# A change to a kernel

A Trainium2 kernel in raw Bass. Each change is traced through the code before it is run; then its result is given, and at the end why.

## The inputs

From the reference program:

~~~python
kernel_name = 'mk_gnn_preln_d1_gnn_r8_425aab'
_drawn_inputs = setup_inputs
def setup_inputs(seed: int=0):
    np.random.seed(seed)
    _w = jnp.asarray
    def _rec_inputs():
        import jax
        import jax.numpy as jnp
        _gk = jax.random.key(seed)
        x = -0.000202 + 1 * jax.random.normal(jax.random.fold_in(_gk, 1), (12500, 128), jnp.float32)
        _s = jax.random.randint(jax.random.fold_in(_gk, 2), (100000,), 0, 12500, jnp.int32)
        _d = jax.random.randint(jax.random.fold_in(_gk, 3), (100000,), 0, 12500, jnp.int32)
        _loop = jnp.arange(12500, dtype=jnp.int32)
        src = jnp.concatenate([_s, _d, _loop])
        dst = jnp.concatenate([_d, _s, _loop])
        _o = jnp.argsort(dst, stable=True)
        src = src[_o]
        dst = dst[_o]
        edge_attr_16 = 0.000254156 + 0.999948 * jax.random.normal(jax.random.fold_in(_gk, 11), (212500, 16), jnp.float32)
        return (x, src, dst, edge_attr_16)
    x, src, dst, edge_attr_16 = _rec_inputs()
    def _L0_gnn_setup():
        import jax, jax.numpy as jnp
        import numpy as np
        N, E = (6250, 100000)
        D, ED, L = (128, 16, 3)
        key = jax.random.key(seed)
        ks = jax.random.split(key, 16)
        inp = {'x': jax.random.normal(ks[0], (N, D), jnp.float32), 'edge_index': jax.random.randint(ks[1], (2, E), 0, N, jnp.int64), 'edge_attr': jax.random.normal(ks[2], (E, ED), jnp.float32), 'enc_w': jax.random.normal(ks[3], (D, D), jnp.float32) / np.sqrt(D), 'enc_b': jnp.zeros((D,), jnp.float32), 'edge_w': jax.random.normal(ks[4], (L, ED, D), jnp.float32) / np.sqrt(ED), 'edge_b': jnp.zeros((L, D), jnp.float32), 'mlp_w1': jax.random.normal(ks[5], (L, D, 2 * D), jnp.float32) / np.sqrt(D), 'mlp_b1': jnp.zeros((L, 2 * D), jnp.float32), 'mlp_w2': jax.random.normal(ks[6], (L, 2 * D, D), jnp.float32) / np.sqrt(2 * D), 'mlp_b2': jnp.zeros((L, D), jnp.float32), 'eps': jnp.zeros((L,), jnp.float32), 'out_w': jax.random.normal(ks[7], (D * (L + 1), D), jnp.float32) / np.sqrt(D * (L + 1)), 'out_b': jnp.zeros((D,), jnp.float32)}
        return inp
    _L0_gnn_all = _L0_gnn_setup()
    _L0_gnn_in = {k: v for k, v in _L0_gnn_all.items() if k in ('enc_w', 'enc_b', 'edge_w', 'edge_b', 'mlp_w1', 'mlp_b1', 'mlp_w2', 'mlp_b2', 'eps', 'out_w', 'out_b')}
    del _L0_gnn_all
    return {'x': x, 'src': src, 'dst': dst, 'edge_attr_16': edge_attr_16, 'L0_gnn_enc_w': _L0_gnn_in['enc_w'], 'L0_gnn_enc_b': _L0_gnn_in['enc_b'], 'L0_gnn_edge_w': _L0_gnn_in['edge_w'], 'L0_gnn_edge_b': _L0_gnn_in['edge_b'], 'L0_gnn_mlp_w1': _L0_gnn_in['mlp_w1'], 'L0_gnn_mlp_b1': _L0_gnn_in['mlp_b1'], 'L0_gnn_mlp_w2': _L0_gnn_in['mlp_w2'], 'L0_gnn_mlp_b2': _L0_gnn_in['mlp_b2'], 'L0_gnn_eps': _L0_gnn_in['eps'], 'L0_gnn_out_w': _L0_gnn_in['out_w'], 'L0_gnn_out_b': _L0_gnn_in['out_b']}
def setup_inputs(seed=0):
    import zlib
    import numpy as np
    out = dict(_drawn_inputs(seed))
    spreads = {'L0_gnn_enc_b': (0.0, 0.1),
     'L0_gnn_edge_b': (0.0, 0.1),
     'L0_gnn_mlp_b1': (0.0, 0.1),
     'L0_gnn_mlp_b2': (0.0, 0.1),
     'L0_gnn_eps': (0.0, 0.1),
     'L0_gnn_out_b': (0.0, 0.1)}
    factors = {}
    for name, (base, spread) in spreads.items():
        noise = np.random.default_rng([zlib.crc32(name.encode()), seed]).standard_normal(out[name].shape)
        drawn = base * np.exp(spread * noise) if base else spread * noise
        out[name] = jnp.asarray(drawn.astype(out[name].dtype))
    for name, factor in factors.items():
        out[name] = (out[name] * factor).astype(out[name].dtype)
    return out
~~~

## The kernel

This version passes the check below. Parts that the changes do not touch are left out, as marked.

~~~python
import concourse.bass as bass
from concourse import mybir
from contextlib import ExitStack
P = 128
D = 128
KE = 16
WIN = 64
TG = 4
EP = P
HB = 8
RING = 16
UT = 4
UC = UT * P
XP = 20
# ... lines 15 to 23 stand in the diff
               eps, out_w, out_b, out, edges, nodes):
    f32, i32 = mybir.dt.float32, mybir.dt.int32
    ALU, ACT, AX = mybir.AluOpType, mybir.ActivationFunctionType, mybir.AxisListType
    NT = x_t.shape[1] // D
    NP = NT * P
    NI = NT // UT
    ND = (-(-nodes // P) - LAST) // UT
    NU = ND + 1
    NR = ND * UT + LAST
    NTR = -(-edges // EP)
    NG = -(-NTR // TG)
    GL = NTR - (NG - 1) * TG
    NFULL = (NG - 1) // RING
    REST = NG - NFULL * RING
    NTE = src_t.shape[1]
# ... lines 39 to 45 stand in the diff
    parts = [0, FIRST] + list(range(XP, NT + 1, XP))
    NPARTS = len(parts) - 1
    assert NT % XP == 0 and FIRST % UT == 0 and FIRST < XP and XP % UT == 0 and HC == 2 and NI > 8
    assert ND * UT + LAST == -(-nodes // P) and NB == -(-NG // HB) and NGP <= P * GR and NI <= NBU
    h_table = [nc.dram_tensor(f"h_table{u}", (NR * P, D), f32).ap() for u in range(2)]
    h_units = [h[0:ND * UC, :].rearrange("(i p j) d -> p i (j d)", p=P, j=UT) for h in h_table]
    h_last = [h[ND * UC:NR * P, :].rearrange("(p j) d -> p (j d)", j=LAST) for h in h_table]
    spans_dram = nc.dram_tensor("spans", (2, NGP), i32).ap()
    ctx = ExitStack()
    with ctx:
        def sb(name, shape, dt=f32):
            return ctx.enter_context(nc.sbuf_tensor(name, shape, dt))
        def sem(name):
            return ctx.enter_context(nc.semaphore(name))
        def sems(name, n):
            return [sem(f"{name}{i}") for i in range(n)]
        out_acc = sb("out_acc", [P, NT, D])
        agg_t = sb("agg_t", [P, NP + WIN])
        rows = sb("rows", [P, RING, TG, D])
# ... lines 65 to 70 stand in the diff
        span = sb("span", [NGP // GR, GR])
        spans_i = sb("spans_i", [NGP // GR, 2, GR], i32)
        base_row = sb("base_row", [1, NGP], i32)
# ... lines 74 to 86 left out
        iota = sb("iota", [P, WIN])
        iota_far = sb("iota_far", [P, WIN])
# ... lines 89 to 91 left out
        edgew = sb("edgew", [KA, L, TG * D])
# ... lines 93 to 97 left out
        outb = sb("outb", [P, D])
# ... lines 99 to 109 left out
        hid = sb("hid", [P, HC, UC])
        h_t = sb("h_t", [P, UC])
        h_n = sb("h_n", [P, UT, D])
# ... lines 113 to 115 left out
        early = rows[:, 8:12, :, :].rearrange("p r t d -> p (r t d)")
        dst_n = early[0:NGP // GR, 0:GR * TG * EP].bitcast(i32).rearrange("c (g e) -> c g e", g=GR)
        below = early[0:1, 0:NB * ND].rearrange("a (b i) -> a b i", i=ND)
        dst_i = rows[:, 12:16, :, :].rearrange("p r t d -> p (r t d)")[0:EP, 0:NTE].bitcast(i32)
        hot_flat = onehot[:, :, :, :].rearrange("p r t w -> p (r t w)")
# ... lines 121 to 133 stand in the diff
        s_x = sems("s_x", NPARTS)
        s_dst = sem("s_dst")
        s_dst_t = sem("s_dst_t")
# ... lines 137 to 140 left out
        s_zeroed = sem("s_zeroed")
        s_step = sem("s_step")
        s_eps = sem("s_eps")
        s_ready = sem("s_ready")
# ... lines 145 to 155 left out
        edge_bias = sem("edge_bias")
# ... lines 157 to 160 left out
        o0_added = sem("o0_added")
# ... lines 162 to 168 left out
        rows_ready = sem("rows_ready")
        seeded = sem("seeded")
        o_added = sem("o_added")
        stored = sem("stored")
        p_stored = sems("p_stored", 4)
        s_w = sem("s_w")
        idx_in = sem("idx_in")
        idx_late = sem("idx_late")
# ... lines 177 to 183 stand in the diff
        f_next, f_idx, f_attr, f_rows, f_got, f_e, f_hot, f_sum, f_msg, f_agg, f_add, f_shift, f_all = (
            sem(n) for n in ("f_next", "f_idx", "f_attr", "f_rows", "f_got", "f_e", "f_hot", "f_sum", "f_msg",
                             "f_agg", "f_add", "f_shift", "f_all"))
        s_out = sem("s_out")
# ... lines 188 to 197 left out
        def wait_apart(eng, s, n):
            eng.wait_ge(s, n)
            eng.sem_inc(s_passed[eng.engine], 1)
        def part_ahead(i):
            return (i + 7) // (XP // UT) + 1, (i + 7) % (XP // UT)
        def by_act(i):
            part, u = part_ahead(i)
            return u in (1, 2, 3) if part < NPARTS else i % 2 == 1
        def wait_copied(eng, i):
            alike = sum(by_act(j) == by_act(i) for j in range(i + 1))
            eng.wait_ge(p_copied_a if by_act(i) else p_copied_v, alike)
        def load_extra(eng):
            eng.wait_ge(s_ready, 1)
            return eng.value_load(extra[0:1, 0:1], min_val=0, max_val=NP // WIN + 1)
        def far_passes(eng, n, one_pass, after=None, before=None):
            with eng.If(n > 0):
                if before:
                    before()
                with eng.Fori(0, n):
                    one_pass()
                if after:
                    after()
        def load_unit(eng, hb):
            return eng.value_load(unit_at[0:1, bass.ds(hb, 1)], min_val=0, max_val=ND)
        def unit_before(unit):
            return nc.s_assert_within(unit - 1, 0, ND - 1, skip_runtime_bounds_check_because=(
                "the table holds 1 to ND or 0, and 0 is branched around"))
        def real_tiles(body, k):
            return GL if isinstance(body, int) and k == REST - 1 else TG
        def uses_of_slot(slot):
            return NFULL + (slot < REST)
        def uses_of_half(half):
            return NFULL + (REST > half * HB)
        def load_left(eng):
            return eng.value_load(unit_at[0:1, NBU:NBU + 1], min_val=0, max_val=ND)
        def nodes_left(eng, first, node_body, before=None):
            with eng.If(first < ND):
                if before:
                    before()
                with eng.Fori(first, ND) as i:
                    node_body(i)
        def load_x(eng, part):
            t = slice(parts[part], parts[part + 1])
            eng.dma_start(out_acc[:, t, :], x_t[:, t.start * D:t.stop * D].rearrange("p (t d) -> p t d", d=D))\
               .then_inc(s_x[part], 16)
        @block.sync
        def _(sp):
            for i in range(NI):
                wait_copied(sp, i)
                made = p_rows[i % 4].rearrange("p t d -> p (t d)")
                if i < ND:
                    sp.dma_start(h_units[0][:, i, :], made).then_inc(p_stored[i % 4], 16)
                else:
                    sp.dma_start(h_last[0], made[:, 0:LAST * D]).then_inc(p_stored[i % 4], 16)
# ... lines 252 to 258 stand in the diff
                    sp.dma_start(edgew[j * KE:(j + 1) * KE, :, cols], edge_w.rearrange("l k n -> k l n"))\
                      .then_inc(s_edgew, 16)
                    sp.dma_start(edgew[KA - 1:KA, :, cols], edge_b.rearrange("(a l) n -> a l n", a=1))\
                      .then_inc(s_edgew, 16)
                if i == 14:
                    sp.dma_start(encb[:, :], enc_b).then_inc(s_par, 16)
                    sp.dma_start(encb_row, enc_b.rearrange("d a -> a d")).then_inc(s_par, 16)
                    sp.dma_start(b1s[:, :], b1).then_inc(s_par, 16)
                    sp.dma_start(b2s[:, :], b2).then_inc(s_par, 16)
                if i == 16:
# ... lines 269 to 304 stand in the diff
            g.sem_inc(stored, 16)
            g.memset(ident[:, :], 0.0).then_inc(s_const, 1)
            g.iota(iota_i[:, :], pattern=[[1, WIN]], base=0, channel_multiplier=0).then_inc(s_const, 1)
            g.iota(ends_i[:, :], pattern=[[UC, ND]], base=UC, channel_multiplier=0).then_inc(s_const, 1)
            g.iota(block_i[:, :], pattern=[[1, NB]], base=0, channel_multiplier=0).then_inc(s_const, 1)
            g.memset(eps1[:, L:L + 1], 0.0).then_inc(s_const, 1)
            g.memset(lneps[:, :], 1e-5).then_inc(s_const, 1)
            g.memset(agg_t[:, NP:NP + WIN], 0.0).then_inc(s_const, 1)
# ... lines 313 to 315 left out
            g.affine_select(out=ident[:, :], in_=ident[:, :], compare_op=ALU.not_equal, fill=1.0, base=0,
                            pattern=[[-1, P]], channel_multiplier=1).then_inc(s_const, 1)
# ... lines 318 to 323 stand in the diff
                if i >= 4:
                    g.wait_ge(p_turn, i - 3)
                for j in range(1, UT):
                    t = i * UT + j
# ... lines 328 to 335 stand in the diff
                if l:
                    g.wait_ge(stored, l * NU * 16 + 16)
                def far_pass():
# ... lines 339 to 345 stand in the diff
                for group in range(NG):
                    slot = group % RING
                    if l == 0 and group == 0:
# ... lines 349 to 363 stand in the diff
            for s in (hid_ready, h_ready):
                act.sem_inc(s, N0)
            for part in range(NPARTS):
                load_x(act, part)
                if part == 1:
# ... lines 369 to 371 left out
            def roots(part):
                t = slice(parts[part], parts[part + 1])
                act.wait_ge(s_var, part + 1)
                nc.scalar.activation(std[:, t], var[:, t], ACT.Sqrt, bias=lneps[:, 0:1], scale=1.0 / D)\
                  .then_inc(s_std, 1)
            def normalise(i):
                if i * UT in parts:
                    act.wait_ge(s_norm, parts.index(i * UT) + 1)
# ... lines 380 to 397 left out
            for i in range(NI):
                keep_turned(i)
                part, u = part_ahead(i)
# ... lines 401 to 409 left out
            for i in range(NI):
# ... lines 411 to 426 left out
                tiles = UT if i < ND else LAST
                real = slice(i * UC, i * UC + tiles * P)
                seed = dict(func=ACT.Identity, bias=encb1[:, 0:1], scale=eps1[:, 0:1])
                last = nc.scalar.activation(by_tile(agg_t[:, real], tiles),
                                            enc_ps[i % 2][:, 0:tiles * P].rearrange("d (j p) -> d j p", j=tiles),
                                            **seed)
                if real.stop < (i + 1) * UC:
                    last = nc.scalar.activation(agg_t[:, real.stop:NP], enc_ps[i % 2][:, tiles * P:UC], **seed)
                last.then_inc(seeded0, 1)
# ... lines 436 to 442 stand in the diff
                act.dma_start(w2s[:, :, :], w2[l, :, :].rearrange("(c p) n -> p c n", p=D))\
                   .then_inc(s_w, 16)
            for l in range(L):
                load_weights(l)
                def relu_z(i, cols=UC):
                    n = i + l * NU
                    for c, ps in enumerate((zh_ps, zt_ps)):
                        wait_apart(act, z_done, n * HC + (c + 1 + N0))
# ... lines 451 to 453 left out
                def relu_h(i, cols=UC):
                    n = i + l * NU
                    act.wait_ge(h_done, n + (1 + N0))
                    act.wait_ge(o_done, n + N0)
# ... lines 458 to 500 stand in the diff
            pe.sem_inc(agg_done, S0)
            for s in (z_done, h_done, tr_done, o_done):
                pe.sem_inc(s, N0)
            pe.wait_ge(s_const, N_CONST)
            def turn(i):
# ... lines 506 to 509 left out
                for j in range(UT):
                    last = nc.tensor.transpose(turn_ps[i % 2][:, j * P:(j + 1) * P], p_hn[i % 4][:, j, :], ident[:, :])
                last.then_inc(p_turn, 1)
            def h0_rows(i):
# ... lines 514 to 516 left out
                for j in range(UT):
                    cols = slice((i * UT + j) * P, (i * UT + j + 1) * P)
                    last = nc.tensor.matmul(h_ps[i % 2][:, j * D:(j + 1) * D], agg_t[:, cols], encw[:, :],
                                            start=True, stop=True)
                last.then_inc(p_h, 1)
            def h0_turned(i):
                if i >= 2:
                    pe.wait_ge(seeded0, i - 1)
                nc.tensor.matmul(enc_ps[i % 2][:, :], encw[:, :], agg_t[:, i * UC:(i + 1) * UC], start=True, stop=True)\
# ... lines 526 to 535 stand in the diff
            pe.wait_ge(s_enc, 16)
            for i in range(NI):
                if i + 1 < NI:
                    turn(i + 1)
# ... lines 540 to 558 stand in the diff
            for l in range(L):
# ... lines 560 to 569 stand in the diff
                    pe.wait_ge(o_added, n + N0)
                    nc.tensor.matmul(zh_ps[:, 0:cols], w1s[:, 0:D], moving, start=True, stop=True).then_inc(z_done, 1)
                    pe.wait_ge(rows_ready, (L - 1) * NU + N0 if l == L - 1 else n + N0)
                    nc.tensor.matmul(zt_ps[:, 0:cols], w1s[:, D:2 * D], moving, start=True, stop=True).then_inc(z_done, 1)
                def node_h(i, cols=UC):
                    n = l * NU + i
                    for c in range(HC):
                        pe.wait_ge(hid_ready, n * HC + (c + 1 + N0))
                        last = nc.tensor.matmul(zh_ps[:, 0:cols], w2s[:, c, :], hid[:, c, 0:cols], start=(c == 0),
                                                stop=(c == HC - 1))
                    last.then_inc(h_done, 1)
                def node_out(i, tiles=UT):
                    n = l * NU + i
                    cols = by_tile(h_t[:, 0:tiles * P], tiles)
                    pe.wait_ge(h_ready, n + (1 + N0))
                    if l < L - 1:
                        for j in range(tiles):
                            last = nc.tensor.transpose(zt_ps[:, j * P:(j + 1) * P], cols[:, j, :], ident[:, :])
                        last.then_inc(tr_done, 1)
                    for j in range(tiles):
                        last = nc.tensor.matmul(zh_ps[:, j * D:(j + 1) * D], cols[:, j, :], outw[:, l + 1, :],
                                                start=True, stop=True)
                    last.then_inc(o_done, 1)
                def node_body(i):
                    node_z(i)
# ... lines 595 to 635 stand in the diff
                node_z(ND, LAST * P)
                node_h(ND, LAST * P)
# ... lines 638 to 644 stand in the diff
            v = nc.vector
            step = [0]
            def own(ins):
                step[0] += 1
                ins.then_inc(s_step, 1)
                dve.wait_ge(s_step, step[0])
            dve.wait_ge(s_const, N_CONST)
            def tile_stats(part, first, n):
                if first == 0:
                    dve.wait_ge(s_x[part], 16)
                for t in range(parts[part] + first, parts[part] + first + n):
                    v.bn_stats(stats[:, t, :], out_acc[:, t, :]).then_inc(s_stats, 1)
            def variance(part):
                t = slice(parts[part], parts[part + 1])
                dve.wait_ge(s_stats, parts[part + 1])
# ... lines 660 to 731 left out
            for i in range(NI):
                if not by_act(i):
                    copy_rows(i)
                part, u = part_ahead(i)
# ... lines 736 to 749 left out
            own(v.tensor_scalar(eps1[:, :], eps1[:, :], 1.0, None, ALU.add))
            own(v.tensor_tensor(encb1[:, :], encb[:, :], eps1[:, 0:1], ALU.mult))
            dve.sem_inc(s_eps, 1)
            dve.wait_ge(s_edgew, 32 * TG)
# ... lines 754 to 771 stand in the diff
                                       numbers[0:EP, :].unsqueeze(1).broadcast_to([EP, tiles, WIN]),
                                       dst_rel[0:EP, bass.ds(g * TG, tiles)].unsqueeze(2).broadcast_to([EP, tiles, WIN]),
                                       ALU.is_equal)
            def load_base(table, g):
# ... lines 776 to 782 stand in the diff
            def far_pass():
                v.tensor_scalar(iota_far[:, :], iota_far[:, :], float(WIN), None, ALU.add).then_inc(f_shift, 1)
                v.tensor_scalar(far_row[:, :], far_row[:, :], float(WIN), float(NP), ALU.add, ALU.min)\
                 .then_inc(f_shift, 1)
# ... lines 787 to 799 stand in the diff
                v.tensor_copy(far_row[:, :], base_row[:, :]).then_inc(f_shift, 1)
# ... lines 801 to 808 stand in the diff
                dve.wait_ge(seeded, l * NU + N0)
                def node_take(i, tiles=UT):
                    n = l * NU + i
                    if l < L - 1:
                        dve.wait_ge(tr_done, n + (1 + N0))
                        dve.wait_ge(stored, n * 16 + 16)
                        v.tensor_copy(h_n[:, 0:tiles, :], zt_ps[:, 0:tiles * P].rearrange("p (t d) -> p t d", d=D))\
                         .then_inc(rows_ready, 1)
                        v.tensor_scalar(agg_t[:, bass.ds(i * UC, tiles * P)], h_t[:, 0:tiles * P],
                                        eps1[:, l + 1:l + 2], None, ALU.mult).then_inc(seeded, 1)
                    dve.wait_ge(o_done, n + (1 + N0))
# ... lines 820 to 853 stand in the diff
                node_take(ND, LAST)
def _node_order(n):
    import numpy as np
    units = (-(-n // P) - LAST) // UT
    tiles = -(-n // (P * XP)) * XP
    order = np.arange(tiles * P).reshape(tiles, P).T.copy()
    for first, count in [(i * UT, UT) for i in range(units)] + [(units * UT, LAST)]:
        order[:, first:first + count] = first * P + np.arange(P * count).reshape(P, count)
    return order
def kernel(x, src, dst, edge_attr_16, L0_gnn_enc_w, L0_gnn_enc_b, L0_gnn_edge_w, L0_gnn_edge_b, L0_gnn_mlp_w1,
# ... lines 864 to 867 left out
    x, src, dst, ea = (np.asarray(a) for a in (x, src, dst, edge_attr_16))
# ... lines 869 to 907 left out
~~~

## The check

Each version is built for the chip and then run in the instruction-level simulator with its race detector on. The run must end, and the outputs must be finite and agree with the reference within bounds. A version can fail by a data race, a semaphore race, a deadlock, NaN or inf, wrong values, a read of memory that it has not written, or a refusal by the build. The simulator fills memory that was never written with NaN and refuses most reads of bytes that still belong to an earlier tile. The race detector takes semaphore waits and drains, with what follows from them, as order. Queue order serves between TensorE's matmuls and transposes, except in the row-tile case below; on another engine it does not order a compute instruction's write after an earlier compute instruction's read, whatever the distance. It also counts as data races, when nothing orders them, two engines on one PSUM bank and 32-partition quadrant, reads included; two matmuls from different row tiles of one tiling mode into one bank and quadrant; and two Pool instructions in which different Q7 cores both read or both write the same 16 partitions, the cores being counted from each operand's start partition. A wait on an engine's compute instruction covers its earlier compute instructions. Most reads of SBUF or PSUM bytes last written under another tensor's name are refused, padding included.

## Change 1, to the kernel above

~~~diff
--- before.py
+++ after.py
@@ -15,9 +15,11 @@
 FIRST = 8
 LAST = 2
 EARLY = 64
-NE_PS = 3
+NE_PS = 4
 NA_PS = 2
-NHOT = 4
+AHEAD = 8
+BATCH = 4
+NHOT = 2 * BATCH
 S0 = 32
 N0 = 4
 def gnn_kernel(nc, x_t, src_t, dst_t, dst_g, ea_t, enc_w, enc_b, edge_w, edge_b, w1, b1, w2, b2,
@@ -39,7 +41,9 @@
     NGP = NTE // TG
     NB = NGP // HB
     NBU = NG // HB
+    NQ = NG // BATCH
     L = w1.shape[0]
+    assert REST == RING and NG % (2 * BATCH) == 0 and RING == 2 * AHEAD and AHEAD == HB == 2 * BATCH
     HC = w1.shape[2] // D
     GR = 4
     KA = TG * KE + 1
@@ -65,6 +69,7 @@
         attr = [sb(f"attr{i}", [KA, HB * EP]) for i in range(2)]
         idx = sb("idx", [P, NTE], i32)
         far_idx = sb("far_idx", [P, TG], i32)
+        far_attr = sb("far_attr", [KA, EP])
         onehot = sb("onehot", [P, NHOT, TG, WIN])
         dst_rel = sb("dst_rel", [P, NTE])
         lo = sb("lo", [NGP // GR, 2, GR])
@@ -121,13 +126,12 @@
         base_all = hot_flat[:, 0:NGP].bitcast(i32)
         stats = hot_flat[:, NGP:NGP + 6 * NT].rearrange("p (t s) -> p t s", s=6)
         bank = [ctx.enter_context(nc.psum_tensor(f"bank{i}", [P, 512], f32)) for i in range(8)]
-        e_ps = bank[0:NE_PS]
-        agg_ps = bank[NE_PS:NE_PS + NA_PS]
-        iota_ps = bank[5][:, 0:WIN]
+        e_ps = [bank[i] for i in (0, 1, 2, 5)]
+        agg_ps = bank[3:3 + NA_PS]
+        iota_ps = [ps[:, BATCH * WIN:(BATCH + 1) * WIN] for ps in agg_ps]
         zh_ps, zt_ps = bank[6], bank[7]
-        turn_ps, enc_ps, h_ps = bank[0:2], bank[2:4], bank[4:6]
-        o0_ps = [bank[i] for i in (6, 7, 0, 1)]
-        outb_ps = bank[4]
+        turn_ps, enc_ps, h_ps = bank[0:2], bank[3:5], bank[6:8]
+        o0_ps = bank[6:8]
         s_par = sem("s_par")
         s_enc = sem("s_enc")
         s_edgew = sem("s_edgew")
@@ -177,7 +181,8 @@
         attr_in = sems("attr_in", 2)
         gathered = sems("gathered", RING)
         e_done = sem("e_done")
-        summed = sem("summed")
+        placed = sem("placed")
+        hot_made = sem("hot_made")
         relued = sem("relued")
         agg_done = sem("agg_done")
         added = sem("added")
@@ -252,7 +257,7 @@
                 if i == 12:
                     sp.dma_start(idx[0:EP, 0:EARLY], src_t[:, 0:EARLY]).then_inc(idx_in, 16)
                 if i == 18:
-                    sp.wait_ge(s_zeroed, 3)
+                    sp.wait_ge(s_zeroed, 4)
                 if 0 <= i - (NI - TG - 2) < TG:
                     j = i - (NI - TG - 2)
                     cols = slice(j * D, (j + 1) * D)
@@ -269,36 +274,55 @@
                     sp.dma_start(eps1[:, 0:L], eps.partition_broadcast(P)).then_inc(s_par, 16)
                     sp.dma_start(outw[:, :, :], out_w.rearrange("(l k) n -> k l n", k=D)).then_inc(s_par, 16)
                     sp.dma_start(outb[:, :], out_b.partition_broadcast(P)).then_inc(s_par, 16)
+            def load_attr(body, half):
+                sp.dma_start(attr[half][0:KA - 1, :], ea_t[:, bass.ds((body * 2 + half) * (HB * EP), HB * EP)])\
+                  .then_inc(attr_in[half], 16)
+            load_attr(0, 0)
             sp.dma_start(dst_n, dst_g.rearrange("c (g e) -> c g e", g=GR)).then_inc(s_dst, 16)
             sp.dma_start(dst_i, dst_t).then_inc(s_dst_t, 16)
             sp.dma_start(idx[0:EP, EARLY:], src_t[:, EARLY:]).then_inc(idx_late, 16)
+            load_attr(0, 1)
+            n_far = load_extra(sp)
             for l in range(L):
                 def far_pass():
                     with sp.Fori(0, NG) as g:
                         take(sp, f_next, 1)
                         sp.dma_start(far_idx[0:EP, :], src_t[:, bass.ds(g * TG, TG)]).then_inc(f_idx, 16)
-                        sp.dma_start(attr[0][0:KA - 1, 0:EP], ea_t[:, bass.ds(g * EP, EP)]).then_inc(f_attr, 16)
-                def load_attr(body, half):
-                    sp.dma_start(attr[half][0:KA - 1, :], ea_t[:, bass.ds((body * 2 + half) * (HB * EP), HB * EP)])\
-                      .then_inc(attr_in[half], 16)
-                sp.wait_ge(e_done, l * NG + S0)
-                load_attr(0, 0)
-                load_attr(0, 1)
-                with nc.Fori(1, NFULL, engines=(mybir.EngineType.SP,), hint_back_edge=True) as c:
+                        sp.dma_start(far_attr[0:KA - 1, :], ea_t[:, bass.ds(g * EP, EP)]).then_inc(f_attr, 16)
+                def store(i):
+                    if l < L - 1:
+                        sp.wait_ge(rows_ready, i + (l * NU + 1 + N0))
+                        sp.dma_start(h_units[(l + 1) % 2][:, bass.ds(i, 1), :],
+                                     h_n[:, :, :].rearrange("p t d -> p (t d)").unsqueeze(1)).then_inc(stored, 16)
+                    else:
+                        sp.wait_ge(o_added, i + (l * NU + 1 + N0))
+                        sp.dma_start(out[:, bass.ds(i * (UT * D), UT * D)].rearrange("p (t d) -> p t d", d=D),
+                                     out_acc[:, bass.ds(i * UT, UT), :]).then_inc(s_out, 16)
+                def store_unit(hb):
+                    unit = load_unit(sp, hb)
+                    with sp.If(unit > 0):
+                        store(unit_before(unit))
+                with nc.Fori(1, NFULL + 1, engines=(mybir.EngineType.SP,), hint_back_edge=True) as c:
                     for half in range(2):
                         sp.wait_ge(e_done, c * RING + (l * NG + half * HB + S0 - HB))
                         load_attr(c, half)
-                for half in range(-(-REST // HB)):
-                    sp.wait_ge(e_done, NFULL * RING + l * NG + half * HB + S0 - HB)
-                    load_attr(NFULL, half)
-                far_passes(sp, load_extra(sp), far_pass)
-            with sp.Fori(0, ND) as i:
-                sp.wait_ge(o_added, i + ((L - 1) * NU + 1 + N0))
-                sp.dma_start(out[:, bass.ds(i * (UT * D), UT * D)].rearrange("p (t d) -> p t d", d=D),
-                             out_acc[:, bass.ds(i * UT, UT), :]).then_inc(s_out, 16)
+                        store_unit(c * 2 + (half - 2))
+                for half in range(2):
+                    if l < L - 1:
+                        sp.wait_ge(e_done, NFULL * RING + l * NG + half * HB + HB + S0)
+                        load_attr(0, half)
+                    store_unit(NFULL * 2 + half)
+                first = load_left(sp)
+                far_passes(sp, n_far, far_pass)
+                nodes_left(sp, first, store)
+                if l < L - 1:
+                    sp.wait_ge(rows_ready, ND + l * NU + (1 + N0))
+                    sp.dma_start(h_last[(l + 1) % 2], h_n[:, 0:LAST, :].rearrange("p t d -> p (t d)"))\
+                      .then_inc(stored, 16)
             sp.wait_ge(o_added, L * NU + N0)
             sp.dma_start(out[:, ND * UT * D:NR * D].rearrange("p (t d) -> p t d", d=D), out_acc[:, ND * UT:NR, :])\
               .then_inc(s_out, 16)
+            sp.wait_ge(stored, (L - 1) * NU * 16 + 16)
             sp.wait_ge(s_out, 16 * NU)
         @block.gpsimd
         def _(g):
@@ -318,6 +342,7 @@
             g.memset(edgew[:, :, :], 0.0).then_inc(s_zeroed, 1)
             for i in range(2):
                 g.memset(attr[i][:, :], 1.0).then_inc(s_zeroed, 1)
+            g.memset(far_attr[:, :], 1.0).then_inc(s_zeroed, 1)
             for i in range(NI):
                 if i * UT in parts:
                     g.wait_ge(s_norm, parts.index(i * UT) + 1)
@@ -328,8 +353,9 @@
                     last = g.tensor_scalar(p_hn[i % 4][:, j, :], out_acc[:, t, :], rstd[:, t:t + 1], nmr[:, t:t + 1],
                                            ALU.mult, ALU.add)
                 last.then_inc(p_norm_g, 1)
-            def gather(l, dst, index):
-                return g.indirect_dma_start(dst, None, h_table[l % 2], bass.IndirectOffsetOnAxis(ap=index, axis=0))
+            def gather(l, dst, index, op=ALU.bypass):
+                return g.indirect_dma_start(dst, None, h_table[l % 2], bass.IndirectOffsetOnAxis(ap=index, axis=0),
+                                            compute_op=op)
             for u in range(4):
                 g.wait_ge(p_stored[u], (NI + 3 - u) // 4 * 16)
             for l in range(L):
@@ -339,7 +365,7 @@
                     with g.Fori(0, NG):
                         take(g, f_idx, 16)
                         for j in range(TG):
-                            gather(l, rows[0:EP, 0, j, :], far_idx[0:EP, j:j + 1]).then_inc(f_rows, 16)
+                            gather(l, rows[0:EP, RING - 1, j, :], far_idx[0:EP, j:j + 1]).then_inc(f_rows, 16)
                         g.wait_ge(f_rows, 16 * TG)
                         g.inc_swdge_sem([f_rows], [16 * TG], mode="sub")
                         g.sem_inc(f_got, 1)
@@ -349,15 +375,12 @@
                         g.wait_ge(idx_in, 16)
                     if l == 0 and group == EARLY // TG:
                         g.wait_ge(idx_late, 16)
-                    if l == 0 and group == HB:
-                        g.wait_ge(s_ready, 1)
-                    if l or group >= RING:
-                        g.wait_ge(agg_done, l * NG + group + 1 + S0 - RING)
+                    g.wait_ge(placed, l * NG + group + 1 + S0)
                     tiles = min(TG, NTR - group * TG)
                     if tiles < TG:
                         g.inc_swdge_sem([gathered[slot]], [16 * (TG - tiles)], mode="add")
                     for t in range(group * TG, group * TG + tiles):
-                        gather(l, rows[0:EP, slot, t % TG, :], idx[0:EP, t:t + 1]).then_inc(gathered[slot], 16)
+                        gather(l, rows[0:EP, slot, t % TG, :], idx[0:EP, t:t + 1], ALU.add).then_inc(gathered[slot], 16)
                 far_passes(g, load_extra(g), far_pass)
         @block.scalar
         def _(act):
@@ -436,7 +459,8 @@
             def far_pass():
                 with act.Fori(0, NG):
                     take(act, f_sum, 1)
-                    nc.scalar.activation(rows[0:EP, 0, :, :], rows[0:EP, 0, :, :], ACT.Relu).then_inc(f_msg, 1)
+                    nc.scalar.activation(rows[0:EP, RING - 1, :, :], rows[0:EP, RING - 1, :, :], ACT.Relu)\
+                      .then_inc(f_msg, 1)
             n_far = load_extra(act)
             def load_weights(l):
                 act.dma_start(w1s[:, :], w1[l, :, :]).then_inc(s_w, 16)
@@ -458,43 +482,28 @@
                     wait_apart(act, seeded, (L - 1) * NU + N0 if l == L - 1 else n + N0)
                     nc.scalar.activation(h_t[:, 0:cols], zh_ps[:, 0:cols], ACT.Relu, bias=b2s[:, l:l + 1])\
                       .then_inc(h_ready, 1)
-                def store(i):
-                    n = i + l * NU
-                    act.wait_ge(rows_ready, n + (1 + N0))
-                    act.dma_start(h_units[(l + 1) % 2][:, bass.ds(i, 1), :],
-                                  h_n[:, :, :].rearrange("p t d -> p (t d)").unsqueeze(1)).then_inc(stored, 16)
-                def store_last():
-                    act.wait_ge(rows_ready, ND + l * NU + (1 + N0))
-                    act.dma_start(h_last[(l + 1) % 2], h_n[:, 0:LAST, :].rearrange("p t d -> p (t d)"))\
-                       .then_inc(stored, 16)
                 def node_body(i):
                     relu_z(i)
                     relu_h(i)
-                    if l < L - 1:
-                        store(i)
-                def edge_body(b, groups):
-                    for k in range(groups):
+                def edge_body(b):
+                    for k in range(RING):
                         half, kk = k // HB, k % HB
-                        if kk == 0 and groups - k >= HB:
+                        if kk == 0:
                             unit = load_unit(act, b * 2 + half)
-                        tiles = real_tiles(b, k)
-                        act.wait_ge(summed, b * RING + (l * NG + k + 1 + S0))
-                        part = rows[0:EP, k, 0:tiles, :]
+                        act.wait_ge(gathered[k], (b + (l * uses_of_slot(k) + 1)) * (16 * TG))
+                        part = rows[0:EP, k, 0:real_tiles(b, k), :]
                         nc.scalar.activation(part, part, ACT.Relu).then_inc(relued, 1)
-                        if kk in (2, 3, 5)[:3 if l < L - 1 else 2] and groups - half * HB >= HB:
+                        if kk in (3, 5):
                             with act.If(unit > 0):
-                                (relu_z if kk == 2 else relu_h if kk == 3 else store)(unit_before(unit))
+                                (relu_z if kk == 3 else relu_h)(unit_before(unit))
                 with nc.Fori(0, NFULL, engines=(mybir.EngineType.Activation,), hint_back_edge=True) as b:
-                    edge_body(b, RING)
-                edge_body(NFULL, REST)
+                    edge_body(b)
+                edge_body(NFULL)
                 first = load_left(act)
                 far_passes(act, n_far, far_pass)
                 nodes_left(act, first, node_body)
                 relu_z(ND, LAST * P)
                 relu_h(ND, LAST * P)
-                if l < L - 1:
-                    store_last()
-            act.wait_ge(stored, (L - 1) * NU * 16 + 16)
         @block.tensor
         def _(pe):
             pe.sem_inc(e_done, S0)
@@ -526,10 +535,10 @@
                   .then_inc(h0_enc, 1)
             def o0(i):
                 pe.wait_ge(h0_ready, i + 1)
-                if i >= 4:
-                    pe.wait_ge(o0_added, i - 3)
+                if i >= 2:
+                    pe.wait_ge(o0_added, i - 1)
                 for j in range(UT):
-                    last = nc.tensor.matmul(o0_ps[i % 4][:, j * D:(j + 1) * D], hid[:, i % 2, j * P:(j + 1) * P],
+                    last = nc.tensor.matmul(o0_ps[i % 2][:, j * D:(j + 1) * D], hid[:, i % 2, j * P:(j + 1) * P],
                                             outw[:, 0, :], start=True, stop=True)
                 last.then_inc(o0_done, 1)
             turn(0)
@@ -540,19 +549,30 @@
                 h0_rows(i)
             pe.wait_ge(p_kept, NI)
             pe.wait_ge(s_par, 16 * N_PAR)
+            def edge_terms(dst, cols, l, tiles=TG):
+                return nc.tensor.matmul(dst[0:EP, 0:tiles * D], cols, edgew[:, l, 0:tiles * D], start=True, stop=True)
+            def e_terms(l, b, k):
+                half, kk = k // HB, k % HB
+                if kk == 0:
+                    wait_apart(pe, attr_in[half], (b + (l * uses_of_half(half) + 1)) * 16)
+                pe.wait_ge(placed, b * RING + (l * NG + k + 1 - NE_PS + S0))
+                edge_terms(e_ps[k % NE_PS], attr[half][:, kk * EP:(kk + 1) * EP], l, real_tiles(b, k))\
+                    .then_inc(e_done, 1)
             h0_turned(0)
+            pe.wait_ge(edge_bias, 1)
+            wait_copied(pe, NI - 2)
+            wait_copied(pe, NI - 1)
             for i in range(NI):
                 if i + 1 < NI:
                     h0_turned(i + 1)
                 o0(i)
+                if i < AHEAD:
+                    e_terms(0, 0, i)
             pe.wait_ge(seeded0, NI)
             pe.wait_ge(o0_added, NI)
-            pe.wait_ge(edge_bias, 1)
-            def edge_terms(dst, cols, l, tiles=TG):
-                return nc.tensor.matmul(dst[0:EP, 0:tiles * D], cols, edgew[:, l, 0:tiles * D], start=True, stop=True)
             def window_sums(dst, slot, hot_slot, tiles=TG):
                 for j in range(tiles):
-                    last = nc.tensor.matmul(dst[:, 0:WIN], rows[0:EP, slot, j, :], onehot[0:EP, hot_slot, j, :],
+                    last = nc.tensor.matmul(dst, rows[0:EP, slot, j, :], onehot[0:EP, hot_slot, j, :],
                                             start=(j == 0), stop=(j == tiles - 1))
                 return last
             n_far = load_extra(pe)
@@ -560,10 +580,10 @@
                 def far_pass():
                     with pe.Fori(0, NG):
                         take(pe, f_attr, 16)
-                        edge_terms(e_ps[0], attr[0][:, 0:EP], l).then_inc(f_e, 1)
+                        edge_terms(e_ps[0], far_attr[:, :], l).then_inc(f_e, 1)
                         take(pe, f_hot, 1)
                         take(pe, f_msg, 1)
-                        window_sums(agg_ps[0], 0, 0).then_inc(f_agg, 1)
+                        window_sums(agg_ps[0][:, 0:WIN], RING - 1, NHOT - 1).then_inc(f_agg, 1)
                 def node_z(i, cols=UC):
                     n = l * NU + i
                     moving = agg_t[:, bass.ds(i * UC, cols)]
@@ -595,41 +615,41 @@
                     node_h(i)
                     node_out(i)
                 pe.wait_ge(s_w, l * 32 + 32)
-                def edge_body(b, groups):
-                    first_group = b * RING + l * NG
-                    def e_terms(k):
+                def sums(b, k):
+                    batch, i = k // BATCH, k % BATCH
+                    if i == 0:
+                        pe.wait_ge(hot_made, b * (RING // BATCH) + (l * NQ + batch + 1 + S0))
+                    pe.wait_ge(relued, b * RING + (l * NG + k + 1))
+                    last = window_sums(agg_ps[batch % NA_PS][:, i * WIN:(i + 1) * WIN], k, k % NHOT, real_tiles(b, k))
+                    if i == BATCH - 1:
+                        last.then_inc(agg_done, 1)
+                def edge_body(b):
+                    for k in range(RING):
                         half, kk = k // HB, k % HB
                         if kk == 0:
-                            wait_apart(pe, attr_in[half], (b + (l * uses_of_half(half) + 1)) * 16)
-                        edge_terms(e_ps[k % NE_PS], attr[half][:, kk * EP:(kk + 1) * EP], l, real_tiles(b, k))\
-                            .then_inc(e_done, 1)
-                    def sums(k):
-                        pe.wait_ge(relued, first_group + (k + 1))
-                        window_sums(agg_ps[k % NA_PS], k, k % NHOT, real_tiles(b, k)).then_inc(agg_done, 1)
-                    for k in range(min(2, groups)):
-                        e_terms(k)
-                    for k in range(groups):
-                        half, kk = k // HB, k % HB
-                        if kk == 0 and groups - k >= HB:
                             unit = load_unit(pe, b * 2 + half)
-                        if k + 2 < groups:
-                            e_terms(k + 2)
-                        sums(k)
-                        if kk in (1, 2, 3) and groups - half * HB >= HB:
+                        if k < AHEAD:
+                            e_terms(l, b, k + AHEAD)
+                        elif not isinstance(b, int):
+                            e_terms(l, b + 1, k - AHEAD)
+                        elif l < L - 1:
+                            e_terms(l + 1, 0, k - AHEAD)
+                        sums(b, k)
+                        if kk in (2, 4, 6):
                             with pe.If(unit > 0):
-                                if kk == 1:
-                                    wait_apart(pe, added, first_group + (half * HB + S0))
+                                if kk == 2:
+                                    wait_apart(pe, added, b * RING + (l * NG + half * HB + S0))
                                     node_z(unit_before(unit))
-                                elif kk == 2:
+                                elif kk == 4:
                                     node_h(unit_before(unit))
                                 else:
                                     node_out(unit_before(unit))
                 def all_added():
                     wait_apart(pe, added, l * NG + (NG + S0))
                 with nc.Fori(0, NFULL, engines=(mybir.EngineType.PE,), hint_back_edge=True) as b:
-                    edge_body(b, RING)
+                    edge_body(b)
                 first = load_left(pe)
-                edge_body(NFULL, REST)
+                edge_body(NFULL)
                 far_passes(pe, n_far, far_pass, lambda: take(pe, f_all, 1), all_added)
                 nodes_left(pe, first, node_body, all_added)
                 all_added()
@@ -638,7 +658,8 @@
                 node_out(ND, LAST)
         @block.vector
         def _(dve):
-            dve.sem_inc(summed, S0)
+            dve.sem_inc(placed, S0)
+            dve.sem_inc(hot_made, S0)
             dve.sem_inc(added, S0)
             for s in (seeded, rows_ready, o_added):
                 dve.sem_inc(s, N0)
@@ -754,18 +775,26 @@
             first_bias = edgew[KA - 1:KA, 0, :].rearrange("k (t d) -> k t d", d=D)
             v.tensor_tensor(first_bias, first_bias, encb_row.unsqueeze(1).broadcast_to([1, TG, D]), ALU.add)\
              .then_inc(edge_bias, 1)
-            own(v.tensor_copy(outb_ps.rearrange("p (t d) -> p t d", d=D),
-                              outb[:, :].unsqueeze(1).broadcast_to([P, UT, D])))
+            def place(l, b, k):
+                tiles = real_tiles(b, k)
+                dve.wait_ge(e_done, b * RING + (l * NG + k + 1 + S0))
+                v.tensor_copy(rows[0:EP, k, 0:tiles, :],
+                              e_ps[k % NE_PS][0:EP, 0:tiles * D].rearrange("p (t d) -> p t d", d=D)).then_inc(placed, 1)
             for i in range(NI):
                 if i == 6:
                     find_units()
                 dve.wait_ge(o0_done, i + 1)
                 acc = out_acc[:, i * UT:(i + 1) * UT, :]
-                v.tensor_tensor(acc, o0_ps[i % 4][:, :].rearrange("p (t d) -> p t d", d=D), acc, ALU.add)\
+                v.tensor_tensor(acc, o0_ps[i % 2][:, :].rearrange("p (t d) -> p t d", d=D), acc, ALU.add)\
                  .then_inc(o0_added, 1)
                 dve.wait_ge(o0_added, i + 1)
-                v.tensor_tensor(acc, outb_ps.rearrange("p (t d) -> p t d", d=D), acc, ALU.add)\
+                v.tensor_tensor(acc, outb[:, :].unsqueeze(1).broadcast_to([P, UT, D]), acc, ALU.add)\
                  .then_inc(outb_added, 1)
+                if i == UT:
+                    for u in range(4):
+                        dve.wait_ge(p_stored[u], (NI + 3 - u) // 4 * 16)
+                if i < AHEAD:
+                    place(0, 0, i)
             dve.wait_ge(outb_added, NI)
             def one_hot(slot, numbers, g, tiles=TG):
                 return v.tensor_tensor(onehot[0:EP, slot, 0:tiles, :],
@@ -776,7 +805,7 @@
                 return dve.value_load(table[0:1, bass.ds(g, 1)], min_val=0, max_val=NP)
             def add_window(base, ps):
                 cols = agg_t[:, bass.ds(base, WIN)]
-                return v.tensor_tensor(cols, ps[:, 0:WIN], cols, ALU.add)
+                return v.tensor_tensor(cols, ps, cols, ALU.add)
             def add_terms(slot, ps, tiles=TG):
                 part = rows[0:EP, slot, 0:tiles, :]
                 return v.tensor_tensor(part, ps[0:EP, 0:tiles * D].rearrange("p (t d) -> p t d", d=D), part, ALU.add)
@@ -787,13 +816,13 @@
                 take(dve, f_shift, 2)
                 with dve.Fori(0, NG) as g:
                     dve.sem_inc(f_next, 1)
-                    one_hot(0, iota_far[:, :], g).then_inc(f_hot, 1)
+                    one_hot(NHOT - 1, iota_far[:, :], g).then_inc(f_hot, 1)
                     take(dve, f_e, 1)
                     take(dve, f_got, 1)
-                    add_terms(0, e_ps[0]).then_inc(f_sum, 1)
+                    add_terms(RING - 1, e_ps[0]).then_inc(f_sum, 1)
                     base = load_base(far_row, g)
                     take(dve, f_agg, 1)
-                    add_window(base, agg_ps[0]).then_inc(f_add, 1)
+                    add_window(base, agg_ps[0][:, 0:WIN]).then_inc(f_add, 1)
                     take(dve, f_add, 1)
             def windows_back():
                 v.tensor_copy(iota_far[:, :], iota[:, :]).then_inc(f_shift, 1)
@@ -801,8 +830,9 @@
                 take(dve, f_shift, 2)
                 dve.sem_inc(f_all, 1)
             dve.wait_ge(o0_added, NI)
-            own(v.tensor_copy(iota_ps, iota[:, :]))
             dve.wait_ge(seeded0, NI)
+            for ps in iota_ps:
+                own(v.tensor_copy(ps, iota[:, :]))
             n_far = load_extra(dve)
             bases = [dve.alloc_register(f"base{k}") for k in range(RING)]
             for l in range(L):
@@ -820,34 +850,64 @@
                     acc = out_acc[:, bass.ds(i * UT, tiles), :]
                     v.tensor_tensor(acc, zh_ps[:, 0:tiles * P].rearrange("p (t d) -> p t d", d=D), acc, ALU.add)\
                      .then_inc(o_added, 1)
-                def edge_body(b, groups):
-                    first_group = b * RING + l * NG
-                    def accumulate(k):
+                def one_hots(b, batch):
+                    for k in range(batch * BATCH, (batch + 1) * BATCH):
+                        last = one_hot(k % NHOT, iota_ps[batch % NA_PS], b * RING + k, real_tiles(b, k))
+                    last.then_inc(hot_made, 1)
+                def places(at, b, batch):
+                    for k in range(batch * BATCH, (batch + 1) * BATCH):
+                        place(at, b, k)
+                def accumulate(b, batch):
+                    dve.wait_ge(agg_done, b * (RING // BATCH) + (l * NQ + batch + 1 + S0))
+                    for k in range(batch * BATCH, (batch + 1) * BATCH):
                         base = dve.snap(bases[k], min_val=0, max_val=NP)
-                        dve.wait_ge(agg_done, first_group + (k + 1 + S0))
-                        dve.wait_ge(added, first_group + (k + S0))
-                        add_window(base, agg_ps[k % NA_PS]).then_inc(added, 1)
-                    for k in range(groups):
-                        half, kk = k // HB, k % HB
-                        if kk == 0:
-                            if groups - k >= HB:
-                                unit = load_unit(dve, b * 2 + half)
-                            dve.load(bases[half * HB:(half + 1) * HB], base_row[0:1, bass.ds(b * RING + half * HB, HB)])
-                        tiles = real_tiles(b, k)
-                        one_hot(k % NHOT, iota_ps, b * RING + k, tiles)
-                        if k >= 2:
-                            accumulate(k - 2)
-                        dve.wait_ge(e_done, first_group + (k + 1 + S0))
-                        dve.wait_ge(gathered[k], (b + (l * uses_of_slot(k) + 1)) * (16 * TG))
-                        add_terms(k, e_ps[k % NE_PS], tiles).then_inc(summed, 1)
-                        if kk == 4 and groups - half * HB >= HB:
-                            with dve.If(unit > 0):
-                                node_take(unit_before(unit))
-                    for k in range(max(groups - 2, 0), groups):
-                        accumulate(k)
+                        dve.wait_ge(added, b * RING + (l * NG + k + S0))
+                        i = k % BATCH
+                        add_window(base, agg_ps[batch % NA_PS][:, i * WIN:(i + 1) * WIN]).then_inc(added, 1)
+                def load_bases(b, half):
+                    dve.load(bases[half * HB:(half + 1) * HB], base_row[0:1, bass.ds(b * RING + half * HB, HB)])
+                def take_unit(hb):
+                    unit = load_unit(dve, hb)
+                    with dve.If(unit > 0):
+                        node_take(unit_before(unit))
+                if l == 0:
+                    one_hots(0, 0)
+                places(l, 0, 2)
+                one_hots(0, 1)
                 with nc.Fori(0, NFULL, engines=(mybir.EngineType.DVE,), hint_back_edge=True) as b:
-                    edge_body(b, RING)
-                edge_body(NFULL, REST)
+                    load_bases(b, 0)
+                    places(l, b, 3)
+                    accumulate(b, 0)
+                    one_hots(b, 2)
+                    take_unit(b * 2)
+                    places(l, b + 1, 0)
+                    accumulate(b, 1)
+                    one_hots(b, 3)
+                    load_bases(b, 1)
+                    places(l, b + 1, 1)
+                    accumulate(b, 2)
+                    one_hots(b + 1, 0)
+                    take_unit(b * 2 + 1)
+                    places(l, b + 1, 2)
+                    accumulate(b, 3)
+                    one_hots(b + 1, 1)
+                load_bases(NFULL, 0)
+                load_bases(NFULL, 1)
+                places(l, NFULL, 3)
+                accumulate(NFULL, 0)
+                one_hots(NFULL, 2)
+                take_unit(NFULL * 2)
+                if l < L - 1:
+                    places(l + 1, 0, 0)
+                accumulate(NFULL, 1)
+                one_hots(NFULL, 3)
+                if l < L - 1:
+                    places(l + 1, 0, 1)
+                accumulate(NFULL, 2)
+                if l < L - 1:
+                    one_hots(0, 0)
+                take_unit(NFULL * 2 + 1)
+                accumulate(NFULL, 3)
                 first = load_left(dve)
                 far_passes(dve, n_far, far_pass, windows_back, lambda: dve.wait_ge(added, l * NG + (NG + S0)))
                 nodes_left(dve, first, node_take)
~~~

### Trace

**Step 1. The diff by hunk.**
- Constants: `NE_PS` 3→4, `AHEAD`=8, `BATCH`=4, `NHOT` 4→8; new assert on NG, REST, RING.
- SBUF: `far_attr` added, `onehot` doubled (so `hot_flat` too).
- PSUM: `e_ps` on banks 0, 1, 2, 5; `agg_ps` on 3, 4; an `iota_ps` copy in columns 256–319 of each agg bank; `enc_ps` 3, 4; `h_ps` and `o0_ps` 6, 7; `outb_ps` gone.
- Semaphores: `summed` gone; `placed` and `hot_made` added.
- SP: attr loads start earlier; row stores move here from Activation.
- Pool: a fourth `s_zeroed` memset; gathers add into `rows` after `placed`; far slot is `RING - 1`.
- Activation: waits on `gathered`, node steps at kk 3 and 5.
- PE: `e_terms` runs 8 groups ahead; `agg_done` once per four groups; node steps at kk 2, 4, 6.
- DVE: `place` copies terms into `rows`; one-hots, places and accumulates go in batches of four.

**Step 2. Sizes and the assert.** With 212500 edges, NTR = 1661, NG = 416, GL = 1, NFULL = 25, REST = 16, NQ = 104. 416 % 8 = 0 and REST = RING, so the assert holds. The printed node count gives ND = 24, NU = 25, NT = 100, NI = 25. Growth in SBUF is 4 KiB for `onehot` and 512 B for `far_attr`; the large printed tensors (51200 + 51456 + 32768 + 8192 + 8192 + 6656 × 2 and smaller ones) leave room below 208 KiB, though some declarations are left out.

**Step 3. Prologue places against aliases.** `place(0, 0, i)` for i < 8 writes rows slots 0–7. `early` covers slots 8–11 and `dst_i` 12–15, so `find_units` at i = 6 is not overwritten there. Slots 8–11 are first placed by `places(l, 0, 2)`, after `own(v.tensor_copy(ps, iota[:, :]))`, whose wait covers earlier DVE reads. Where `p_rows` and `p_hn` lie is left out; the added `p_stored` waits at i == UT suggest slots 4–7.

**Step 4. iota and sums in one bank.** Could DVE read `iota_ps[0]` in bank 3 while PE writes sums there? `one_hots(b, 2)` follows `accumulate(b, 0)`, which waits for batch 0's `agg_done`; PE's batch 2 waits for `hot_made`. Batches 1 and 3 in bank 4 alternate likewise, and batch 0 of the next body follows `accumulate(b, 2)`. A start matmul clears written bits and leaves data, as the Trainium skill's PSUM page says, so iota and finished sums survive. This pairing is ordered.

**Step 5. e_ps reuse and the place order.** `e_terms` for group k waits for `placed` to reach k + 1 - 4 + S0, the previous user of that bank. DVE places 0–7, then 8–11, 12–15, then the next body's 0–3, 4–7, 8–11. The counts match group numbers. Gathers wait for `placed` of their own group, so the accumulate lands on copied terms.

**Step 6. First trip, body 0.** Units at hb 0 and 1 must be 0, since a unit is 512 nodes, 512 edges span about 30 sorted nodes (17 edges per node), and 8 groups reach about node 240. PE at k = 0..3 issues terms 8–11 and sums 0–3; DVE places 8–11, makes one-hots of batch 1, enters the loop, and places 12–15 once PE has issued terms 12–15 at k = 4..7. `accumulate(0, 0)` passes. `places(1, 0)` needs terms (1, 0)–(1, 3), issued at PE k = 8..11. PE's sums at k = 8 need `hot_made` of batch 2, made before these places. With no unit nothing else stops PE, so this body runs.

**Step 7. A body with a unit: can PE's wait on `added` be met?** At half 1, kk == 2, so k = 10, PE runs `wait_apart(pe, added, b * RING + (l * NG + half * HB + S0))`. With l = 0, b = 1 this is 24 + S0: groups through 23, which is batch 1 of body 1.

DVE reaches it only at `accumulate(b, 1)`. The printed order before it is `take_unit(b * 2)`, `places(l, b + 1, 0)`, `accumulate(b, 1)`. `places(l, 2, 0)` includes group 3 of body 2, and `place` waits `e_done` ≥ 32 + 3 + 1 + S0.

Who increments that? PE's `e_terms(l, b + 1, k - AHEAD)` with k - 8 = 3, so k = 11. At k = 10 PE has issued only (2, 0), (2, 1), (2, 2), and the `If` at kk == 2 stands after `sums(b, 10)` and before k = 11. PE waits for DVE's accumulate; DVE waits for PE's next term.

**Step 8. The other half.** At half 0, k = 2, PE waits for `added` ≥ b·16 + S0, met by `accumulate(b - 1, 3)`. DVE issues `places(l, b, 2)` before that, which needs group 11 of body b; PE issues it at k = 3. At k = 2 it has issued up to group 10. The same cycle closes, one term short.

**Step 9. Is it escapable?** The wait is inside `pe.If(unit > 0)`. `unit_at` is computed in lines left out, but the table holds units 1 to ND, or 0; unit 0 of 512 nodes is filled by roughly group 18, so a nonzero entry should come near hb 3 (b = 1, half 1), well inside the 52 entries. Leaving every entry zero would send all units to `nodes_left`, which is meant for what remains. Neither queue reorders these waits: DVE is in order, and PE's reordering pulls weight loads only, not past a semaphore wait on its own queue. No other engine increments `e_done` or `added` beyond the starting S0 from PE and DVE, where these lines are visible.

**Step 10. Could either engine be let go by a margin in the counts?** `added` starts at S0 and rises one per group; after `accumulate(1, 0)` it is 20 + S0, short of 24 + S0. `e_done` starts at S0; after (2, 2) it is 35 + S0, short of 36 + S0. No slack exists.

**Step 11. Remaining places.** SP's stores wait for `rows_ready` and `o_added`, downstream of the stuck engines. The last body places batch 0 of layer l + 1 before `accumulate(NFULL, 1)`, with the same shape of cycle. Far passes use slot 15, one-hot slot 7 and `far_attr`, apart from what the next layer has been given; they need a wide span of nodes to run.

**Step 12. Weighing.** Banks, slots and counts checked closed. The cycle of steps 7 and 8 does not depend on timing: every schedule meets it at the first nonzero unit. No race seen in the printed lines comes earlier with certainty. The forecast is a hang, PE on `added` and DVE on `e_done`, in layer 0 around body 1.

Verdict before the run: it deadlocks (chance of passing: 4 in 100).

### Result

The version deadlocked.

~~~text
DeadlockException: Deadlock detected!
simulate(): machine quiescent with 6 timeline(s) still parked — deadlock:
  Core 0: PE waits for DVE, DVE waits for PE.
  The program has branches, so an instruction said to be still to come may never run.
  Core 0: PE is stuck at I-19289 (EventSemaphore, just before kernel.py:591): added (Sem177) is 52 and must be >= 56. DVE I-21597 (TensorTensor, kernel.py:808) adds 1 on each pass of its loop, and DVE is stuck in that loop at I-21734; 95 more instructions would add to it.
  Core 0: DVE is stuck at I-21734 (TensorCopy, kernel.py:781): e_done (Sem172) is 67 and must be >= 68. PE I-19083 (Matmult, kernel.py:553) adds 1 on each pass of its loop, and PE is stuck in that loop at I-19289; 87 more instructions would add to it.
  Core 0: ACT is stuck at I-17621 (EventSemaphore, just before kernel.py:475): z_done (Sem137) is 4 and must be >= 5. PE I-19135 (Matmult, kernel.py:591) adds 1 on each pass of its loop, and PE is stuck in that loop at I-19289; 35 more instructions would add to it.
  Core 0: SP is stuck at I-24091 (FusedRegOps, just before kernel.py:295): rows_ready (Sem143) is 4 and must be >= 5. DVE I-21695 (TensorCopy, kernel.py:845) adds 1 on each pass of its loop, and DVE is stuck in that loop at I-21734; 11 more instructions would add to it.
  Core 0: PL is stuck at I-1351 (RegisterMove, just before kernel.py:357): placed (Sem173) is 67 and must be >= 68. DVE I-21574 (TensorCopy, kernel.py:781) adds 1 on each pass of its loop, and DVE is stuck in that loop at I-21734; 83 more instructions would add to it.
~~~

## Trying a fix

Step 7's cycle: PE parks with `added` 52 below 56, DVE with `e_done` 67 below 68; step 8 gives its half-0 twin. Moving `node_z` to kk 3, after the missing term, breaks both, the last body's too; `node_h` and `node_out` follow Activation's relus at 5 and 7.

~~~diff
--- before.py
+++ after.py
@@ -636,10 +636,10 @@
                             e_terms(l + 1, 0, k - AHEAD)
                         sums(b, k)
-                        if kk in (2, 4, 6):
+                        if kk in (3, 5, 7):
                             with pe.If(unit > 0):
-                                if kk == 2:
+                                if kk == 3:
                                     wait_apart(pe, added, b * RING + (l * NG + half * HB + S0))
                                     node_z(unit_before(unit))
-                                elif kk == 4:
+                                elif kk == 5:
                                     node_h(unit_before(unit))
                                 else:
~~~

At k = 11 PE issues term (b + 1, 3) before its wait, so `places` ends and `accumulate(b, 1)` raises `added` to 56; at k = 3, term 11 frees `accumulate(b - 1, 3)`. Activation's relus at kk 3 and 5 follow the group's own relu, so PE's sums are not held. `take_unit` stands after the places that need k = 7 or 15. The first unit path has never completed, so a race there or in left-out lines remains possible. Chance of passing: 77 in 100.

The patched version passed the check.

The run passed: every loop ended and no race was reported; the patched version was not run on a chip. Moving `node_z` behind the missing term cures the fault. The patch gives up PE's one-group lead: `node_z` and `node_h` now share kk 3 and 5 with Activation's `relu_z` and `relu_h`, and `node_out` moves from 6 to 7. The moves of `node_h` and `node_out` were not tested apart from that of `node_z`.

## Why change 1 failed

The rule that decides the case is in the code: each in-order stream holds back the other's increment. A wait placed ahead of the producer's next term closes a cycle when the consumer wants that term first.

The older kernel also had this kind of `added` wait. There `accumulate(k - 2)` came before the wait for term k, and terms ran two groups ahead in the same body.

A chip would hang as well; the Trainium skill's page on debugging hangs lists unsatisfiable semaphore waits as a cause (not run).

The trace in hindsight. Steps 7 and 10 decided it, and both hold. Step 9 estimated the first nonzero entry without the left-out lines that compute `unit_at`; the result settles it at body 1, half 1, the first unit (`z_done` 4 of 5). Step 3's guess about slots 4–7 also rests on left-out lines, and the message does not speak of it. Step 8's cycle and step 11's last-body cycle were not reached in the failing run; in the patched version PE's later wait opens both, and that run ended.

To carry over. When a change makes one engine produce further ahead and batches the consumer's work, check for each wait of the producer on the consumer, in a branch or not, that the consumer's waits before the awaited increment need from the producer, directly or through another engine, only what it issued before that wait, counting to the last item of the batch.
